# A change to a kernel

A Trainium2 kernel in raw Bass. Each change is traced through the code before it is run; then its result is given, and at the end why.

## The inputs

From the reference program:

~~~python
kernel_name = 'mk_gnn_ffn_d2_gnn_r8_99e1e2'
~~~

The reference program's inputs, by name, type and shape:

~~~text
x: float32 [1250, 512]
src: int32 [20000]
dst: int32 [20000]
L0_gnn_W: float32 [512, 1536]
L0_ffn_gate_w: float32 [512, 8]
L0_ffn_w1: float32 [8, 512, 256]
L0_ffn_w2: float32 [8, 256, 256]
L0_ffn_w3: float32 [8, 256, 512]
L0_ffn_n1: float32 [8, 256]
L0_ffn_n2: float32 [8, 256]
L1_gnn_W: float32 [512, 512]
L1_gnn_b: float32 [512]
L1_gnn_gamma: float32 [512]
L1_gnn_beta: float32 [512]
L1_ffn_w_gating: float32 [512, 6]
L1_ffn_gamma: float32 [512]
L1_ffn_w1: float32 [6, 512, 256]
L1_ffn_w2: float32 [6, 256, 512]
~~~

## The kernel

This version passes the check below. Parts that the changes do not touch are left out, as marked.

~~~python
import math
from contextlib import ExitStack
import concourse.bass as bass
from concourse import mybir
F32 = mybir.dt.float32
BF16 = mybir.dt.bfloat16
I32 = mybir.dt.int32
U32 = mybir.dt.uint32
U16 = mybir.dt.uint16
ALU = mybir.AluOpType
ACT = mybir.ActivationFunctionType
X_AXIS = mybir.AxisListType.X
N, E = 1250, 20000
P, T = 125, 10
D, C = 512, 4
HEADS, DH = 8, 64
# ... lines 17 to 29 left out
TM = 128
E0, H0, K0 = 8, 256, 2
MT0 = (K0 * N + E0 * (TM - 1)) // TM
E1, H1 = 6, 256
MT1 = (N + E1 * (TM - 1)) // TM
LANES = 3
LN_EPS, RMS_EPS, GATE_EPS = 1e-5, 1e-6, 1e-9
# ... lines 37 to 40 left out
KPIECES = ((0, 417), (417, 834), (834, N))
PAIRS = HEADS // 2
# ... lines 43 to 50 stand in the diff
def gnn_moe_kernel(nc, x, src, dst, L0_gnn_W, L0_ffn_gate_w, L0_ffn_w1, L0_ffn_w2, L0_ffn_w3,
                   L0_ffn_n1, L0_ffn_n2, L1_gnn_W, L1_gnn_b, L1_gnn_gamma, L1_gnn_beta,
# ... lines 53 to 61 stand in the diff
            return ctx.enter_context(nc.sbuf_tensor(name, shape, dt))
        def sem(name):
            return ctx.enter_context(nc.semaphore(name))
        X = sb("X", [P, T, D])
        XN = sb("XN", [P, T, D])
        XT = sb("XT", [128, C, N])
        R_W = sb("R_W", [128, 6144])
        R_B = sb("R_B", [128, 22500])
        R_A = sb("R_A", [128, 7680])
# ... lines 71 to 93 left out
        zero_rows = R_B[:, 17000:17512]
# ... lines 95 to 99 left out
        N1B = R_W[:, 0:2048]
        N2B = R_W[:, 2048:4096]
# ... lines 102 to 106 left out
        rowsA, rowsAT, hid1, norm1, norm1T = (ring(0, 512, 3), ring(1536, 512, 2), ring(2560, 256, 2),
                                              ring(3072, 256, 3), ring(3840, 256, 2))
        hid2, norm2, norm2T, madeA = ring(4352, 256, 2), ring(4864, 256, 2), ring(5376, 256, 2), ring(5888, 512, 3)
# ... lines 110 to 123 left out
        rows = [R_A[0:P, D * n:D * n + D] if n < 12 else R_B[0:P, D * (n - 12):D * (n - 12) + D]
                for n in range(K0 * T)]
        count_rows = [R_B[0:P, 14308 + N * k:14308 + N * k + N] for k in range(5)]
        ident = sb("ident", [128, 128])
# ... lines 128 to 144 left out
        mv = sb("mv", [128, T, 2])
        rstd = sb("rstd", [128, T])
        half_pow = sb("half_pow", [128, T])
        before = sb("before", [128, 128])
        ones = sb("ones", [128, 128])
        gate_w = sb("gate_w", [128, C, 8])
        logits = R_A[0:P, 6900:6980].rearrange("p (a b) -> p a b", a=10)
        top = R_A[0:P, 6980:7060].rearrange("p (a b) -> p a b", a=10)
        top_i = R_A[0:P, 7060:7140].bitcast(U32).rearrange("p (a b) -> p a b", a=10)
        pick = R_A[0:P, 7140:7160].rearrange("p (a b) -> p a b", a=10)
        iota8 = sb("iota8", [P, 8])
        iotaT = sb("iotaT", [1, MT0])
        mask = R_A[0:P, 7160:7400].rearrange("p (a b c) -> p a b c", a=3, b=10)
        place = R_A[0:128, 7400:7480].rearrange("p (a b) -> p a b", a=10)
        cnt = sb("cnt", [128, 5, 8])
        cnt_i = sb("cnt_i", [128, 8], I32)
        owner = R_B[0:1, 12288:12288 + 8 * MT0].rearrange("p (t e) -> p t e", e=8)
        owner_f = sb("owner_f", [1, MT0])
        owner_i = sb("owner_i", [1, MT0], I32)
        slot_f = sb("slot_f", [P, 2, T])
        slot = sb("slot", [P, 2, T], I32)
        gates = sb("gates", [P, 4, T])
        sq = [R_B[:, 12544 + H0 * k:12544 + H0 * k + H0] for k in range(LANES)]
        ssum = sb("ssum", [128, LANES])
        rms = sb("rms", [128, LANES])
# ... lines 170 to 176 stand in the diff
            packed_out unpacked_out ct_made ln_made ln_masked
            ct_turned ct_moved counts_out0 counts_out1
            dve_chain ln_stat ln_rstd xn_made xt_turned xt_moved
# ... lines 180 to 186 stand in the diff
            hg_stat hg_rstd hg_shift hg_gelu
            unit_rms xg_made gate1_in w1b_in w2b_in gam_in log1_made g1_step g1_exp rank1_made deg_out_made
# ... lines 189 to 191 left out
        s = {n: sem(n) for n in names.split()}
        rows_in = [sem(f"rows_in{k}") for k in range(T)]
# ... lines 194 to 199 stand in the diff
        logs_out = [s["logs_out0"], s["logs_out1"]]
        xs_in = [s["xs_in0"], s["xs_in1"], s["xs_in2"]]
        y_out = [s["y_out0"], s["y_out1"], s["y_out2"]]
        G0 = MT0 // LANES
        @block.sync
        def _(sp):
# ... lines 206 to 208 left out
            sp.dma_start(X[112:P, :, :], x_rows[112:P]).then_inc(S("x_in"), 16)
            for k in range(5):
                sp.dma_start(X[0:112, 2 * k:2 * k + 2, :], x_rows[0:112, 2 * k:2 * k + 2, :])\
                  .then_inc(count_rows_in[k], 16)
            for part, done in ((1, S("w_in")), (0, S("wq_in")), (2, S("wq_in"))):
                sp.dma_start(Wqkv[:, :, part * D:part * D + D],
                             L0_gnn_W[:, part * D:part * D + D].rearrange("(c p) n -> p c n", c=C)).then_inc(done, 16)
            def move(dest, source, done):
                for a, z in SHARES:
                    sp.dma_start(dest[a:z], source[a:z]).then_inc(done, 16)
# ... lines 219 to 228 stand in the diff
                move(logs_d[:, b * P:b * P + P].rearrange("(i p) d -> p i d", p=P), ln_stage[b % 2], logs_out[b % 2])
            def load_logs(i):
                if i > 1:
                    sp.wait_ge(S("z_made"), 6 * PAIRS * (i - 1))
                move(LNB[i % 2], logs_d[i * P:i * P + P, :], logs_in[i % 2])
            for done in logs_out:
                sp.wait_ge(done, 16 * T)
            load_logs(0)
# ... lines 237 to 243 stand in the diff
                move(count_rows[i % 5], counts_d[i * P:i * P + P, :], count_rows_in[i % 5])
            load_logs(2)
            load_logs(3)
            sp.wait_ge(S("deg_out_made"), T)
            for e in range(E0):
                sp.dma_start(W3E[:, e, :].rearrange("p (c n) -> p c n", c=2),
# ... lines 250 to 264 stand in the diff
                    if wait is not None:
                        sp.wait_ge(turned, wait)
                    sp.dma_start(xs[k][:, :], slots[bass.ds(t * TM, TM), :]).then_inc(ins[k], 16)
                def store(t, k, g):
                    sp.wait_ge(moved, g * LANES + k + 1)
                    sp.dma_start(made[bass.ds(t * TM, TM), :], ys[k][:, :]).then_inc(outs[k], 16)
# ... lines 271 to 276 left out
                        store(g * LANES + k, k, g)
                if meanwhile is not None:
# ... lines 279 to 297 stand in the diff
                if t == 4:
                    load_counts()
# ... lines 300 to 303 left out
            sp.wait_ge(S("y_made"), MT0)
            sp.wait_ge(rows_in[T - 1], 16 * K0)
            move(CS_C, counts_d[2 * C * P:N, :].rearrange("(i p) d -> p i d", p=P), S("counts_in2"))
            for v, dest in ((L1_gnn_b, BIAS), (L1_gnn_gamma, GAMMA), (L1_gnn_beta, BETA)):
                sp.dma_start(dest, v.partition_broadcast(128)).then_inc(S("vec_in"), 16)
            sp.wait_ge(S("agg_made"), 1)
            for e in range(E1):
# ... lines 311 to 317 stand in the diff
            for e in range(E1):
                sp.dma_start(W2B[:, e, :].rearrange("p (c n) -> p c n", c=2),
                             L1_ffn_w2[e].rearrange("(c p) n -> p c n", c=2)).then_inc(S("w2b_in"), 16)
            sp.wait_ge(S("rows1_out"), 16 * T)
            mix_loads(slots1_d, made1_d, MT1 // LANES, xs_in, S("z_turned"), y_out, S("yy_moved"))
            for i in range(T):
# ... lines 324 to 330 stand in the diff
            pe.wait_ge(S("idx_step"), 5)
# ... lines 332 to 344 left out
            def count_tile(k, first, last):
                pe.matmul(bank(0, P, 512), oh_dst[:, k, :], oh_src[:, k, 0:512], start=first, stop=last,
                          skip_group_check=True)
# ... lines 348 to 435 left out
            def route(i, n_exp):
                for c in range(C):
                    ins = pe.matmul(bank(2, P, n_exp, 8 * i), XT[:, c, i * P:i * P + P],
                                    gate_w[:, c, 0:n_exp], start=c == 0, stop=c == C - 1,
                                    skip_group_check=True)
                return ins
            def row_turner(made0, n0, source, n_exp=0):
                def turn_row(i):
# ... lines 444 to 449 left out
                    if n_exp and i:
                        pe.wait_ge(S("xt_moved"), n0 + i)
                        route(i - 1, n_exp)
                return turn_row
            def turn_rows(made0, n0, source, n_exp=0):
                turn_row = row_turner(made0, n0, source, n_exp)
                for i in range(T):
                    turn_row(i)
            pe.wait_ge(S("ct_moved"), 3 * T)
            pe.wait_ge(S("qkv_moved"), 32)
# ... lines 460 to 467 stand in the diff
            def scores(u, thirds):
                i, j = u // PAIRS, u % PAIRS
                for t in thirds:
                    a, z = KPIECES[t]
                    g = 3 * u + t
                    for h in range(2):
                        r = DH * h
                        above_zero(pe, S("z_made"), 2 * (g - 2) + h + 1 if g > 1 else 0)
                        pe.matmul(bank(2 * h + g % 2, P, z - a), QT[r:r + DH, j, i * P:i * P + P],
                                  KT[r:r + DH, j, a:z], start=True, stop=True).then_inc(S("s_made"), 1)
            def turn_weights(u):
                for b in range(BLOCKS):
                    n = ring_at(u, b)
                    release_ring(n - 3)
                    for k in range(4):
                        h, kt = (4 * b + k) // T, (4 * b + k) % T
                        pe.wait_ge(S("p_made"), 2 * u + h + 1)
                        ins = pe.transpose(bank(4 + n % 3, P, P, k * P), SC[u % 2][h][:, kt * P:kt * P + P],
                                           ident[0:P, 0:P])
                    ins.then_inc(S("p_turned"), 1)
            def weigh_values(u):
# ... lines 489 to 494 stand in the diff
                    for h in range(2):
# ... lines 496 to 499 left out
                ins.then_inc(S("o_made"), 1)
            def turn_output(u):
                pe.wait_ge(S("ot_moved"), u + 1)
                above_zero(pe, S("x_added"), 2 * u)
                pe.transpose(bank(7, P, 128, 256), OT[u % 2], ident[:, :]).then_inc(S("ot_turned"), 1)
            scores(0, (0, 1, 2))
# ... lines 506 to 533 stand in the diff
                for c in range(n):
                    ins = pe.transpose(bank(bk, 128, rows_, c * rows_), source[:, c * 128:c * 128 + 128],
# ... lines 536 to 664 left out
        def _(act):
# ... lines 666 to 690 left out
            def move_projected(n):
                b = bank(5 + n % 3)
                act.wait_ge(S("qkv_made"), n + 1)
                if n < 24:
                    part, j, (a, z) = 1 - n // 12, n % 4, PIECES[n // 4 % 3]
                    act.activation((KT if part else QT)[:, j, a:z], b[:, 0:z - a], ACT.Copy,
                                   scale=1.0 if part else DH ** -0.5).then_inc(S("qkv_moved"), 1)
# ... lines 698 to 738 left out
            def row_mover(n0):
                def move_row(i):
                    act.wait_ge(S("xt_turned"), n0 + i + 1)
                    act.activation(XT[:, :, i * P:i * P + P],
# ... lines 743 to 752 stand in the diff
                               scale=-1.0, accum_out=den[:, 2 * (u % 2) + h:2 * (u % 2) + h + 1])\
                   .then_inc(S("p_made"), 1)
            def move_block(u, b):
                act.wait_ge(S("p_turned"), BLOCKS * u + b + 1)
                above_zero(act, S("o_made"), u - 1)
# ... lines 758 to 763 stand in the diff
                act.activation(OT[u % 2], bank(7, 128, P), ACT.Copy).then_inc(S("ot_moved"), 1)
            move_projected(32)
# ... lines 766 to 782 stand in the diff
                act.wait_ge(S("xs_turned"), t + 1)
                above_zero(act, S("h1_made"), t - 1)
                act.activation(rowsAT[t % 2], bank(t % 2), ACT.Copy).then_inc(S("xs_moved"), 1)
            def first_gelu(t):
                act.wait_ge(S("h1_made"), t + 1)
                above_zero(act, S("n1_made"), t - 1)
                act.activation(hid1[t % 2], bank(2, TM, H0), ACT.Gelu).then_inc(S("g1_made"), 1)
# ... lines 790 to 851 left out
        def _(pool):
            c = [0]
            def link(ins):
                c[0] += 1
                ins.then_inc(S("pool_chain"), 1)
                pool.wait_ge(S("pool_chain"), c[0])
# ... lines 858 to 862 left out
            link(pool.iota(tile_off[:, :], [[P, T]], base=0, channel_multiplier=0,
                           allow_small_or_imprecise_dtypes=True))
# ... lines 865 to 868 left out
            pool.iota(span_tmp[:, 0, :], [[1, 2], [2, 80]], base=0, channel_multiplier=0,
                      allow_small_or_imprecise_dtypes=True)
            pool.iota(span_tmp[:, 1, :], [[1, 2], [2, 80]], base=int(BIG), channel_multiplier=0,
# ... lines 872 to 885 stand in the diff
                link(pool.tensor_scalar(r, mv[0:P, i, 1:2], 1.0, LN_EPS, ALU.mult, ALU.add))
                if scale is None:
                    pool.tensor_tensor(r, r, half_pow[0:P, 0:1], ALU.pow).then_inc(made, 1)
                else:
                    link(pool.tensor_tensor(r, r, half_pow[0:P, 0:1], ALU.pow))
# ... lines 891 to 904 stand in the diff
            pool.tensor_tensor(inv_in[:, :], inv_in[:, :], half_pow[0:P, :], ALU.pow)
            pool.tensor_tensor(inv_out[:, :], inv_out[:, :], half_pow[0:P, :], ALU.pow).then_inc(S("degi_made"), 1)
            def inverse_rms(k, squares, n, made):
                pool.wait_ge(squares, n)
                pool.tensor_tensor(rms[:, k:k + 1], ssum[:, k:k + 1], half_pow[:, 0:1], ALU.pow).then_inc(made, 1)
# ... lines 910 to 914 left out
            for k in range(LANES):
                pool.wait_ge(y_out[k], 16 * (MT0 // LANES))
            pool.wait_ge(S("y_made"), MT0)
            for i in range(T + 4):
                if i > 3:
                    n = i - 4
                    rstd_tile(S("ln_stat"), 2 * T + n + 1, n, inv_out[:, n:n + 1], S("ln_rstd"))
                for k in range(K0 if i < T else 0):
                    pool.indirect_dma_start(rows[K0 * i + k], None, made0_d,
                                            bass.IndirectOffsetOnAxis(ap=slot[:, k, i:i + 1], axis=0))\
                        .then_inc(rows_in[i], 16)
# ... lines 926 to 932 stand in the diff
                pool.tensor_tensor(q, q, half_pow[0:P, 0:1], ALU.pow).then_inc(S("unit_rms"), 1)
# ... lines 934 to 951 left out
        def _(dve):
            c = [0]
            def link(ins):
                c[0] += 1
                ins.then_inc(S("dve_chain"), 1)
                dve.wait_ge(S("dve_chain"), c[0])
# ... lines 958 to 996 left out
            link(dve.tensor_reduce(ctl_f[:, T:T + 1], bank(7, 1, T, 336), X_AXIS, ALU.min))
            dve.tensor_copy(ctl[:, 0:T + 1], ctl_f[:, 0:T + 1]).then_inc(S("ctl_ready"), 1)
# ... lines 999 to 1014 stand in the diff
                    dve.wait_ge(S("x_in"), 16)
                if i % 2 == 0:
                    dve.wait_ge(count_rows_in[i // 2], 16)
                c[0] += 1
                summed[i] = c[0]
                dve.bn_stats(stats[0:P, i, :], X[:, i, :]).then_inc(S("dve_chain"), 1)
            def first_moments(i):
                dve.wait_ge(S("dve_chain"), summed[i])
                dve.bn_aggr(mv[0:P, i, :], stats[0:P, i, :]).then_inc(S("ln_stat"), 1)
# ... lines 1024 to 1136 left out
            def inverse_den(u):
# ... lines 1138 to 1142 left out
                dve.scalar_tensor_tensor(rden[:, two], neg_max[:, two], -0.1 * NEG, rden[:, two],
                                         ALU.is_lt, ALU.mult).then_inc(S("rden_made"), 1)
            def add_output(u):
                i, j = u // PAIRS, u % PAIRS
                dve.wait_ge(S("ot_turned"), u + 1)
                dve.wait_ge(S("rden_made"), 2 * u + 2)
                for h in range(2):
                    xa = X[:, i, (2 * j + h) * DH:(2 * j + h) * DH + DH]
# ... lines 1151 to 1156 stand in the diff
                   .then_inc(S("deg_out_made"), 1)
            for done in counts_out:
# ... lines 1159 to 1185 stand in the diff
                link(ins)
# ... lines 1187 to 1210 stand in the diff
                for i in range(1, T):
                    link(dve.tensor_tensor(place[:, i, :], place[:, i - 1, :], tot[:, i - 1, :], ALU.add))
                link(dve.tensor_tensor(cnt[:, 0, :], place[:, T - 1, :], tot[:, T - 1, :], ALU.add))
                link(dve.tensor_scalar(cnt_i[:, :], cnt[:, 0, :], float(TM - 1), None, ALU.add))
                link(dve.tensor_scalar(cnt_i[:, :], cnt_i[:, :], 7, None, ALU.logical_shift_right))
                link(dve.tensor_copy(cnt[:, 1, :], cnt_i[:, :]))
                link(dve.memset(cnt[:, 4, :], 1.0))
                link(dve.tensor_tensor_scan(cnt[:, 2, :], cnt[:, 4, :], cnt[:, 1, :], 0.0, ALU.mult, ALU.add))
                link(dve.tensor_tensor(cnt[:, 3, :], cnt[:, 2, :], cnt[:, 1, :], ALU.subtract))
                link(dve.tensor_scalar(cnt[:, 3, :], cnt[:, 3, :], float(TM), None, ALU.mult))
                link(dve.tensor_tensor(place[0:P, :, :], place[0:P, :, :],
                                       bank(3, P, 8 * T).rearrange("p (i e) -> p i e", e=8), ALU.add))
                link(dve.tensor_tensor(place[0:P, :, :], place[0:P, :, :],
                                       cnt[0:P, 3:4, :].to_broadcast([P, T, 8]), ALU.add))
                for k, m in enumerate(masks):
                    link(dve.tensor_tensor(logits[:, :, :], m, place[0:P, :, :], ALU.mult))
                    link(dve.tensor_reduce(slot_f[:, k, :], logits[:, :, :], X_AXIS, ALU.add))
                    link(dve.tensor_copy(slot[:, k, :], slot_f[:, k, :]))
                link(dve.tensor_tensor(owner[:, 0:tiles, :], iotaT[:, 0:tiles].unsqueeze(2).to_broadcast([1, tiles, 8]),
                                       cnt[0:1, 2:3, :].to_broadcast([1, tiles, 8]), ALU.is_ge))
                link(dve.tensor_reduce(owner_f[:, 0:tiles], owner[:, 0:tiles, :], X_AXIS, ALU.add))
# ... lines 1232 to 1239 stand in the diff
                hidden_of[t] = dve.value_load(owner_i[0:1, t:t + 1], min_val=0, max_val=E0 - 1) * H0
                dve.wait_ge(S("g1_made"), t + 1)
# ... lines 1242 to 1277 left out
            def add_rows(i, n, gate, nth):
                dve.scalar_tensor_tensor(X[:, i, :], rows[n], gate, X[:, i, :],
# ... lines 1280 to 1286 stand in the diff
                dve.wait_ge(rows_in[i], 16 * K0)
                for k in range(K0):
# ... lines 1289 to 1302 left out
            def scale_shift(j):
# ... lines 1304 to 1307 left out
                dve.scalar_tensor_tensor(HG[j % 3], HG[j % 3], rstd[0:P, j:j + 1], BETA[0:P, :],
                                         ALU.mult, ALU.add).then_inc(S("hg_shift"), 1)
            def add_layer(j):
                dve.wait_ge(S("hg_gelu"), j + 1)
# ... lines 1312 to 1318 stand in the diff
                dve.wait_ge(S("unit_rms"), j + 1)
                dve.wait_ge(S("xn_made"), 2 * T + j + 1)
# ... lines 1321 to 1323 left out
                dve.scalar_tensor_tensor(XN[:, j, :], XM[j], inv_out[:, j:j + 1], GAM1[0:P, :],
                                         ALU.mult, ALU.mult).then_inc(S("xg_made"), 1)
# ... lines 1326 to 1381 left out
def kernel(**inputs):
# ... lines 1383 to 1388 left out
    for name in _INS:
        a = _np.ascontiguousarray(inputs[name])
        arrays[f"in_{name}_dram"] = a
        args.append(nc.dram_tensor(f"in_{name}_dram", a.shape, _mybir.dt.from_np(a.dtype), kind="ExternalInput").ap())
    for i, (shape, dtype) in enumerate(_OUTS):
        dt = _mybir.dt.from_np(_np.dtype(dtype))
        args.append(nc.dram_tensor(f"out_{i}_dram", shape, dt, kind="ExternalOutput").ap())
# ... lines 1396 to 1398 left out
~~~

## The check

Each version is built for the chip and then run in the instruction-level simulator with its race detector on. The run must end, and the outputs must be finite and agree with the reference within bounds. A version can fail by a data race, a semaphore race, a deadlock, NaN or inf, wrong values, a read of memory that it has not written, or a refusal by the build. The simulator fills memory that was never written with NaN and refuses most reads of bytes that still belong to an earlier tile.

## Change 1, to the kernel above

~~~diff
--- before.py
+++ after.py
@@ -43,8 +43,21 @@
 UNITS = T * PAIRS
 BLOCKS = 5
 ACT_BLOCKS, DVE_BLOCKS = (0, 1, 3), (2, 4)
+CAP = 1280
+ZEROED = E0 * CAP // TM + MT0 - K0 * N // TM
+STATS_AT, ROWS_AT, LOGITS_AT, RANKS_AT = 5, 6, 7, 8
+RING = []
+for _u in range(UNITS):
+    RING += [(_u, _b) for _b in range(BLOCKS)]
+    if _u >= ROWS_AT and (_u - ROWS_AT) % PAIRS == 0:
+        RING.append(("row", (_u - ROWS_AT) // PAIRS))
+RING.append(("row", T - 1))
+RING_AT = {entry: n for n, entry in enumerate(RING)}
 def ring_at(u, b):
-    return BLOCKS * u + b
+    return RING_AT[(u, b)]
+def tile_at(u, first):
+    i = (u - first) // PAIRS
+    return i if u >= first and (u - first) % PAIRS == 0 and i < T else None
 def above_zero(eng, sem, value):
     if not (isinstance(value, int) and value <= 0):
         eng.wait_ge(sem, value)
@@ -53,9 +66,9 @@
                    L1_ffn_w_gating, L1_ffn_gamma, L1_ffn_w1, L1_ffn_w2, out):
     counts_d = nc.dram_tensor("counts_d", (N, N), F32).ap()
     logs_d = nc.dram_tensor("logs_d", (N, N), F32).ap()
-    slots0_d = nc.dram_tensor("slots0_d", (MT0 * TM, D), F32).ap()
+    slots0_d = nc.dram_tensor("slots0_d", (ZEROED * TM, D), F32).ap()
     slots1_d = nc.dram_tensor("slots1_d", (MT1 * TM, D), F32).ap()
-    made0_d = nc.dram_tensor("made0_d", (MT0 * TM, D), F32).ap()
+    made0_d = nc.dram_tensor("made0_d", (ZEROED * TM, D), F32).ap()
     made1_d = nc.dram_tensor("made1_d", (MT1 * TM, D), F32).ap()
     with ExitStack() as ctx:
         def sb(name, shape, dt=F32):
@@ -170,7 +183,11 @@
         ps = ctx.enter_context(nc.psum_tensor("ps", [128, 8 * 512], F32))
         def bank(b, rows=128, cols=512, off=0):
             return ps[0:rows, 512 * b + off:512 * b + off + cols]
-        normed = [XN[:, i, :] for i in range(T)]
+        XR = [R_A[0:P, 5000 + D * k:5000 + D * k + D] for k in range(3)]
+        counted = sb("counted", [126, 2, 8])
+        work = sb("work", [P, 2, 8])
+        base_f = sb("base_f", [1, MT0])
+        base_i = sb("base_i", [1, MT0], I32)
         names = """x_in edges_in w_in wq_in wg_in consts zero_made zeros_out
             idx_step idx_turned span_step diag_made span_sums ctl_sums ctl_ready
             win_made hot slots_free gen_win gen_hot gen_free gen_step
@@ -180,7 +197,8 @@
             qkv_made qkv_moved s_made z_made p_made p_turned pt_moved_a pt_moved_v o_made ot_moved ot_turned
             rden_made x_added x_stored
             gate_in w1e_in w2e_in w3e_in nrm_in log_made mask_made rank_made gen_fold
-            slot_made gate_step gate_exp rows_out xs_in0 xs_in1 xs_in2 xs_turned xs_moved h1_made g1_made
+            picked rank_taken count_made rows_out0 rows_out1 rows_out2
+            slot_made gate_step gate_exp xs_in0 xs_in1 xs_in2 xs_turned xs_moved h1_made g1_made
             ss_made rms_made n1_made h1_turned h1_moved h2_made g2_made ss2_made
             rms2_made h2_scaled n2_made h2_turned h2_moved y_made y_moved y_out0 y_out1 y_out2
             counts_in0 counts_in1 counts_in2 logs_out0 logs_out1 vec_in hs_made agg_made agt_moved hg_made hg_biased
@@ -194,6 +212,7 @@
         def S(n):
             return s[n]
         block = ctx.enter_context(nc.Block())
+        rows_out = [s["rows_out0"], s["rows_out1"], s["rows_out2"]]
         count_rows_in = [sem(f"count_rows_in{k}") for k in range(5)]
         logs_in = [sem("logs_in0"), sem("logs_in1")]
         counts_out = [s["counts_out0"], s["counts_out1"]]
@@ -219,10 +238,12 @@
             sp.dma_start(gate_w[:, :, :], L0_ffn_gate_w.rearrange("(c p) n -> p c n", c=C)).then_inc(S("gate_in"), 16)
             sp.wait_ge(S("zero_made"), 1)
             sp.wait_ge(S("wq_in"), 32)
-            for d, n in ((slots0_d, MT0), (slots1_d, MT1)):
-                sp.dma_start(d.rearrange("(t p) d -> p t d", p=TM),
-                             zero_rows.unsqueeze(1).to_broadcast([TM, n, D])).then_inc(S("zeros_out"), 16)
+            def zero_tiles(d, a, z):
+                sp.dma_start(d[a * TM:z * TM, :].rearrange("(t p) d -> p t d", p=TM),
+                             zero_rows.unsqueeze(1).to_broadcast([TM, z - a, D])).then_inc(S("zeros_out"), 16)
+            zero_tiles(slots1_d, 0, MT1)
             for b in range(T):
+                zero_tiles(slots0_d, 9 * b, min(9 * b + 9, ZEROED))
                 sp.wait_ge(S("ct_moved"), 3 * b + 3)
                 move(counts_d[:, b * P:b * P + P].rearrange("(i p) d -> p i d", p=P), stage[b % 2], counts_out[b % 2])
                 sp.wait_ge(S("ln_masked"), b + 1)
@@ -237,7 +258,7 @@
             load_logs(1)
             for done in counts_out:
                 sp.wait_ge(done, 16 * T)
-            sp.wait_ge(S("zeros_out"), 32)
+            sp.wait_ge(S("zeros_out"), 16 * (T + 1))
             for i in range(T):
                 if i > 4:
                     sp.wait_ge(S("deg_out_made"), i - 4)
@@ -250,15 +271,18 @@
                              L0_ffn_w3[e].rearrange("(c p) n -> p c n", c=2)).then_inc(S("w3e_in"), 16)
             for i in range(4, T):
                 load_logs(i)
-            sp.wait_ge(S("x_added"), T * HEADS)
+            sp.wait_ge(S("s_made"), 6 * UNITS)
             for e in range(E0):
                 sp.dma_start(W1E[:, e, :].rearrange("p (c n) -> p c n", c=C),
                              L0_ffn_w1[e].rearrange("(c p) n -> p c n", c=C)).then_inc(S("w1e_in"), 16)
-            for n_, dest in ((L0_ffn_n1, N1B), (L0_ffn_n2, N2B)):
-                sp.dma_start(dest, n_.rearrange("e h -> (e h)").partition_broadcast(128)).then_inc(S("nrm_in"), 16)
+            sp.wait_ge(S("z_made"), 6 * UNITS)
             for e in range(E0):
                 sp.dma_start(W2E[:, e, :].rearrange("p (c n) -> p c n", c=2),
                              L0_ffn_w2[e].rearrange("(c p) n -> p c n", c=2)).then_inc(S("w2e_in"), 16)
+            sp.wait_ge(S("o_made"), UNITS)
+            for n_, dest in ((L0_ffn_n1, N1B), (L0_ffn_n2, N2B)):
+                sp.dma_start(dest, n_.rearrange("e h -> (e h)").partition_broadcast(128)).then_inc(S("nrm_in"), 16)
+            sp.wait_ge(S("ot_turned"), UNITS)
             sp.dma_start(WG, L1_gnn_W.rearrange("(c p) n -> p c n", c=C)).then_inc(S("wg_in"), 16)
             def mix_loads(slots, made, groups, ins, turned, outs, moved, meanwhile=None):
                 def load(t, k, wait):
@@ -279,19 +303,23 @@
                     meanwhile()
                 for k in range(LANES):
                     store((groups - 1) * LANES + k, k, groups - 1)
-            sp.wait_ge(S("log_made"), 1)
+            sp.wait_ge(S("log_made"), T)
             for done in counts_out:
                 sp.wait_ge(done, 16 * T)
             move(CS_A, counts_d[0:C * P, :].rearrange("(i p) d -> p i d", p=P), S("counts_in0"))
-            sp.wait_ge(S("rows_out"), 16 * K0 * T)
+            sp.wait_ge(S("slot_made"), 1)
+            for k in range(3):
+                sp.wait_ge(rows_out[k], 16 * K0 * len(range(k, T, 3)))
+            base = {}
             def load_counts():
                 move(CS_B, counts_d[C * P:2 * C * P, :].rearrange("(i p) d -> p i d", p=P), S("counts_in1"))
             def load_rows0(t):
                 above_zero(sp, S("xs_turned"), t - 2)
-                sp.dma_start(rowsA[t % 3], slots0_d[t * TM:t * TM + TM, :]).then_inc(xs_in[t % 3], 16)
+                base[t] = sp.value_load(base_i[0:1, t:t + 1], min_val=0, max_val=(ZEROED - 1) * TM)
+                sp.dma_start(rowsA[t % 3], slots0_d[bass.ds(base[t], TM), :]).then_inc(xs_in[t % 3], 16)
             def store_rows0(t):
                 sp.wait_ge(S("y_moved"), t + 1)
-                sp.dma_start(made0_d[t * TM:t * TM + TM, :], madeA[t % 3]).then_inc(y_out[t % 3], 16)
+                sp.dma_start(made0_d[bass.ds(base[t], TM), :], madeA[t % 3]).then_inc(y_out[t % 3], 16)
             for t in range(MT0 + 2):
                 if t < MT0:
                     load_rows0(t)
@@ -311,7 +339,6 @@
                 sp.dma_start(W1B[:, e, :].rearrange("p (c n) -> p c n", c=C),
                              L1_ffn_w1[e].rearrange("(c p) n -> p c n", c=C)).then_inc(S("w1b_in"), 16)
             sp.dma_start(GAM1, L1_ffn_gamma.partition_broadcast(128)).then_inc(S("gam_in"), 16)
-            sp.wait_ge(S("log_made"), 1)
             sp.dma_start(gate_w[:, :, 0:E1], L1_ffn_w_gating.rearrange("(c p) n -> p c n", c=C))\
               .then_inc(S("gate1_in"), 16)
             sp.wait_ge(S("agg_made"), 3 * C)
@@ -324,7 +351,7 @@
                 sp.wait_ge(S("x_stored"), i + 1)
                 move(out[P * i:P * i + P, :], X[:, i, :], S("out_done"))
             sp.wait_ge(S("out_done"), 32 * T)
-            sp.wait_ge(S("zeros_out"), 32)
+            sp.wait_ge(S("zeros_out"), 16 * (T + 1))
         @block.tensor
         def _(pe):
             pe.wait_ge(S("consts"), 1)
@@ -460,8 +487,10 @@
             def release_ring(n):
                 if n < 0:
                     return
-                u, b = n // BLOCKS, n % BLOCKS
-                if b in ACT_BLOCKS:
+                u, b = RING[n]
+                if u == "row":
+                    pe.wait_ge(S("xt_moved"), T + b + 1)
+                elif b in ACT_BLOCKS:
                     pe.wait_ge(S("pt_moved_a"), 3 * u + ACT_BLOCKS.index(b) + 1)
                 else:
                     pe.wait_ge(S("pt_moved_v"), 2 * u + DVE_BLOCKS.index(b) + 1)
@@ -489,6 +518,10 @@
                 j = u % PAIRS
                 above_zero(pe, S("ot_moved"), u)
                 above_zero(pe, S("x_added"), 2 * u)
+                if tile_at(u + 1, LOGITS_AT) is not None:
+                    pe.wait_ge(S("picked"), tile_at(u + 1, LOGITS_AT) + 1)
+                if tile_at(u + 1, RANKS_AT) is not None:
+                    pe.wait_ge(S("rank_taken"), tile_at(u + 1, RANKS_AT) + 1)
                 for b in range(BLOCKS):
                     release_ring(ring_at(u, b))
                 for kt in range(T):
@@ -506,28 +539,51 @@
             for n in range(32, 34):
                 project(n)
             pe.wait_ge(S("qkv_moved"), 34)
-            for u in range(UNITS + 2):
+            def turn_normed_row(i):
+                n = RING_AT[("row", i)]
+                release_ring(n - 3)
+                pe.wait_ge(S("xn_made"), T + i + 1)
+                for c in range(C):
+                    ins = pe.transpose(bank(4 + n % 3, 128, P, c * P), XR[i % 3][:, c * 128:c * 128 + 128],
+                                       ident[0:P, 0:P])
+                ins.then_inc(S("xt_turned"), 1)
+            def route_tile(i):
+                if i == 0:
+                    pe.wait_ge(S("gate_in"), 16)
+                pe.wait_ge(S("xt_moved"), T + i + 1)
+                for c in range(C):
+                    ins = pe.matmul(bank(7, P, E0, 128), XT[:, c, i * P:i * P + P], gate_w[:, c, 0:E0],
+                                    start=c == 0, stop=c == C - 1, skip_group_check=True)
+                ins.then_inc(S("log_made"), 1)
+            def rank_tile(i):
+                pe.wait_ge(S("mask_made"), i + 1)
+                pe.matmul(bank(7, 126, 8, 136), before[0:126, 0:126], counted[:, i % 2, :], start=True, stop=True,
+                          skip_group_check=True).then_inc(S("rank_made"), 1)
+            for u in range(UNITS - PAIRS + RANKS_AT + 1):
                 if u + 1 < UNITS:
                     scores(u + 1, (0, 1))
-                if u >= 2:
+                if 2 <= u < UNITS + 2:
                     turn_output(u - 2)
+                if tile_at(u, LOGITS_AT) is not None:
+                    route_tile(tile_at(u, LOGITS_AT))
+                if tile_at(u, RANKS_AT) is not None:
+                    rank_tile(tile_at(u, RANKS_AT))
                 if u < UNITS:
                     turn_weights(u)
+                if tile_at(u, ROWS_AT) is not None:
+                    turn_normed_row(tile_at(u, ROWS_AT))
                 if u + 1 < UNITS:
                     scores(u + 1, (2,))
                 if 1 <= u <= UNITS:
                     weigh_values(u - 1)
-            pe.wait_ge(S("x_added"), T * HEADS)
             def rank(mask_sem, mask_v, m, made):
                 pe.wait_ge(mask_sem, mask_v)
                 pe.matmul(bank(3, P, 8 * T), before[0:P, 0:P], m, start=True, stop=True)
                 pe.matmul(bank(3, 128, 8 * T, 128), ones[0:P, :], m, start=True, stop=True,
                           skip_group_check=True).then_inc(made, 1)
-            pe.wait_ge(S("gate_in"), 16)
-            turn_rows(T, T, normed, E0)
-            pe.wait_ge(S("xt_moved"), 2 * T)
-            route(T - 1, E0).then_inc(S("log_made"), 1)
-            rank(S("mask_made"), 3, mask[:, 2, :, :].rearrange("p i e -> p (i e)"), S("rank_made"))
+            pe.wait_ge(S("rank_taken"), T)
+            pe.matmul(bank(6, 1, 8), ident[0:126, 125:126], counted[:, T % 2, :], start=True, stop=True)\
+              .then_inc(S("count_made"), 1)
             pe.wait_ge(S("slot_made"), 1)
             pe.wait_ge(S("w1e_in"), 16 * E0)
             def turn_lane(k, bk, source, n, turned, rows_=TM):
@@ -743,10 +799,6 @@
                                    bank(i % 2, 128, C * P).rearrange("p (c n) -> p c n", c=C), ACT.Copy)\
                        .then_inc(S("xt_moved"), 1)
                 return move_row
-            def move_rows(n0):
-                move_row = row_mover(n0)
-                for i in range(T):
-                    move_row(i)
             def exponential(u, h):
                 act.wait_ge(S("z_made"), 6 * u + 5 + h)
                 act.activation(SC[u % 2][h], SC[u % 2][h], ACT.Exp, bias=neg_max[:, 2 * (u % 2) + h:2 * (u % 2) + h + 1],
@@ -758,6 +810,12 @@
                 act.activation(PT[u % 2][:, 4 * b:4 * b + 4, :],
                                bank(4 + ring_at(u, b) % 3, P, 4 * P).rearrange("p (i n) -> p i n", n=P),
                                ACT.Copy).then_inc(S("pt_moved_a"), 1)
+            def move_normed_row(i):
+                n = RING_AT[("row", i)]
+                act.wait_ge(S("xt_turned"), T + i + 1)
+                act.activation(XT[:, :, i * P:i * P + P],
+                               bank(4 + n % 3, 128, C * P).rearrange("p (c n) -> p c n", c=C), ACT.Copy)\
+                   .then_inc(S("xt_moved"), 1)
             def move_output(u):
                 act.wait_ge(S("o_made"), u + 1)
                 above_zero(act, S("ot_turned"), u - 1)
@@ -766,17 +824,18 @@
             exponential(0, 0)
             exponential(0, 1)
             move_projected(33)
-            for u in range(UNITS + 1):
+            for u in range(UNITS - PAIRS + ROWS_AT + 1):
                 if u < UNITS:
                     for b in ACT_BLOCKS:
                         move_block(u, b)
+                if tile_at(u, ROWS_AT) is not None:
+                    move_normed_row(tile_at(u, ROWS_AT))
                 if u + 1 < UNITS:
                     exponential(u + 1, 0)
-                if u >= 1:
+                if 1 <= u <= UNITS:
                     move_output(u - 1)
                 if u + 1 < UNITS:
                     exponential(u + 1, 1)
-            move_rows(T)
             act.wait_ge(S("gate_step"), 1)
             act.activation(gates[:, 0, :], gates[:, 0, :], ACT.Exp).then_inc(S("gate_exp"), 1)
             def move_tile(t):
@@ -872,14 +931,14 @@
                       allow_small_or_imprecise_dtypes=True)
             link(pool.iota(spans[:, 0:2], [[P, 2]], base=0, channel_multiplier=P,
                            allow_small_or_imprecise_dtypes=True))
-            pool.affine_select(out=before[:, :], in_=ones[:, :], compare_op=ALU.is_gt, fill=0.0, base=0,
-                               pattern=[[1, 128]], channel_multiplier=-1)
+            link(pool.affine_select(out=before[:, :], in_=ones[:, :], compare_op=ALU.is_gt, fill=0.0, base=0,
+                                    pattern=[[1, 128]], channel_multiplier=-1))
+            pool.affine_select(out=before[:, :], in_=before[:, :], compare_op=ALU.not_equal, fill=1.0, base=-125,
+                               pattern=[[0, 128]], channel_multiplier=1)
+            link(pool.iota(counted[:, 0, :], [[CAP, 8]], base=0, channel_multiplier=0,
+                           allow_small_or_imprecise_dtypes=True))
             pool.affine_select(out=ident[:, :], in_=ident[:, :], compare_op=ALU.not_equal, fill=1.0, base=0,
                                pattern=[[-1, 128]], channel_multiplier=1).then_inc(S("consts"), 1)
-            def rstd_all(waited, n, eps, made):
-                pool.wait_ge(waited, n)
-                link(pool.tensor_scalar(rstd[0:P, :], mv[0:P, :, 1], 1.0, eps, ALU.mult, ALU.add))
-                pool.tensor_tensor(rstd[0:P, :], rstd[0:P, :], half_pow[0:P, :], ALU.pow).then_inc(made, 1)
             def rstd_tile(waited, n, i, scale, made):
                 r = rstd[0:P, i:i + 1]
                 pool.wait_ge(waited, n)
@@ -891,14 +950,32 @@
                     pool.tensor_tensor(r, r, scale, ALU.mult).then_inc(made, 1)
             for i in range(T):
                 rstd_tile(S("ln_stat"), i + 1, i, None, S("ln_rstd"))
-            rstd_all(S("ln_stat"), 2 * T, LN_EPS, S("ln_rstd"))
-            pool.wait_ge(S("slot_made"), 1)
-            pool.wait_ge(S("zeros_out"), 32)
-            pool.wait_ge(S("xn_made"), 2 * T)
-            for k in range(K0):
-                for i in range(T):
+            def masks_of(i):
+                pool.wait_ge(S("picked"), i + 1)
+                above_zero(pool, S("rank_taken"), i)
+                for k in range(K0):
+                    ins = pool.tensor_scalar(mask[:, k, i, :], iota8[:, :], pick[:, i, k:k + 1], None, ALU.is_equal)
+                link(ins)
+                pool.tensor_tensor(counted[0:P, i % 2, :], mask[:, 0, i, :], mask[:, 1, i, :], ALU.add)\
+                    .then_inc(S("mask_made"), 1)
+            def slots_for(i):
+                pool.wait_ge(S("rank_taken"), i + 1)
+                for k in range(K0):
+                    ins = pool.tensor_tensor(work[:, k, :], mask[:, k, i, :], counted[0:P, (i + 1) % 2, :], ALU.mult)
+                link(ins)
+                link(pool.tensor_tensor(work[:, :, 0:4], work[:, :, 0:4], work[:, :, 4:8], ALU.add))
+                link(pool.tensor_tensor(work[:, :, 0:2], work[:, :, 0:2], work[:, :, 2:4], ALU.add))
+                link(pool.tensor_tensor(slot_f[:, :, i:i + 1], work[:, :, 0:1], work[:, :, 1:2], ALU.add))
+                link(pool.tensor_copy(slot[:, :, i], slot_f[:, :, i]))
+                if i == 0:
+                    pool.wait_ge(S("zeros_out"), 16 * (T + 1))
+                for k in range(K0):
                     pool.indirect_dma_start(slots0_d, bass.IndirectOffsetOnAxis(ap=slot[:, k, i:i + 1], axis=0),
-                                            XN[:, i, :], None).then_inc(S("rows_out"), 16)
+                                            XR[i % 3], None).then_inc(rows_out[i % 3], 16)
+            for i in range(T):
+                rstd_tile(S("ln_stat"), T + i + 1, i, None, S("ln_rstd"))
+                masks_of(i)
+                slots_for(i)
             pool.wait_ge(S("deg_out_made"), T)
             link(pool.tensor_scalar(inv_in[:, :], deg_in[:, :], 1.0, None, ALU.max))
             link(pool.tensor_scalar(inv_out[:, :], deg_out[:, :], 1.0, None, ALU.max))
@@ -926,7 +1003,7 @@
             def next_norms(j):
                 rstd_tile(S("ln_stat"), 3 * T + j + 1, j, None, S("ln_rstd"))
                 r, q = rstd[0:P, j:j + 1], inv_out[:, j:j + 1]
-                pool.wait_ge(S("ln_rstd"), T + 1 + T + j + 1)
+                pool.wait_ge(S("ln_rstd"), 3 * T + j + 1)
                 link(pool.tensor_tensor(q, mv[0:P, j, 1:2], r, ALU.mult))
                 link(pool.tensor_tensor(q, q, r, ALU.mult))
                 link(pool.tensor_scalar(q, q, 1.0, LN_EPS, ALU.mult, ALU.add))
@@ -999,16 +1076,6 @@
             def row_stats(source, i):
                 link(dve.bn_stats(stats[0:P, i, :], source[:, i, :]))
                 dve.bn_aggr(mv[0:P, i, :], stats[0:P, i, :]).then_inc(S("ln_stat"), 1)
-            def layer_norm_rows(n, source, scale=None):
-                dve.wait_ge(S("ln_rstd"), n)
-                for i in range(T):
-                    if scale is None:
-                        dve.tensor_scalar(XN[:, i, :], source[:, i, :], mv[0:P, i, 0:1], rstd[0:P, i:i + 1],
-                                          ALU.subtract, ALU.mult).then_inc(S("xn_made"), 1)
-                    else:
-                        link(dve.tensor_scalar(XN[:, i, :], source[:, i, :], mv[0:P, i, 0:1], rstd[0:P, i:i + 1],
-                                               ALU.subtract, ALU.mult))
-                        scale(i)
             summed = {}
             def first_stats(i):
                 if i == 0:
@@ -1151,6 +1218,38 @@
                     dve.scalar_tensor_tensor(xa, bank(7, P, DH, 256 + h * DH),
                                              rden[:, 2 * (u % 2) + h:2 * (u % 2) + h + 1], xa,
                                              ALU.mult, ALU.add).then_inc(S("x_added"), 1)
+            def normed_row(i):
+                dve.wait_ge(S("ln_rstd"), T + i + 1)
+                above_zero(dve, rows_out[i % 3], 16 * K0 * (i // 3))
+                dve.tensor_scalar(XR[i % 3], X[:, i, :], mv[0:P, i, 0:1], rstd[0:P, i:i + 1],
+                                  ALU.subtract, ALU.mult).then_inc(S("xn_made"), 1)
+            def pick_two(i):
+                link(dve.tensor_copy(logits[:, i, :], bank(7, P, E0, 128)))
+                link(dve.max(top[:, i, :], logits[:, i, :]))
+                link(dve.max_index(top_i[:, i, :], top[:, i, :], logits[:, i, :]))
+                dve.tensor_copy(pick[:, i, :], top_i[:, i, 0:2]).then_inc(S("picked"), 1)
+            def take_ranks(i):
+                dve.tensor_copy(counted[:, (i + 1) % 2, :], bank(7, 126, 8, 136)).then_inc(S("rank_taken"), 1)
+            def take_counts():
+                dve.wait_ge(S("count_made"), 1)
+                link(dve.tensor_scalar(cnt_i[0:1, :], bank(6, 1, 8), float(TM - 1), None, ALU.add))
+                link(dve.tensor_scalar(cnt_i[0:1, :], cnt_i[0:1, :], 7, None, ALU.logical_shift_right))
+                link(dve.tensor_copy(cnt[0:1, 0, :], cnt_i[0:1, :]))
+                link(dve.scalar_tensor_tensor(cnt[0:1, 1, :], iota8[0:1, :], -float(CAP // TM), cnt[0:1, 0, :],
+                                              ALU.mult, ALU.add))
+                link(dve.memset(cnt[0:1, 4, :], 1.0))
+                link(dve.tensor_tensor_scan(cnt[0:1, 2, :], cnt[0:1, 4, :], cnt[0:1, 1, :], 0.0, ALU.mult, ALU.add))
+                link(dve.tensor_scalar(cnt[0:1, 3, :], cnt[0:1, 1, :], -float(TM), float(CAP), ALU.mult, ALU.add))
+                link(dve.tensor_tensor(owner, iotaT[:, :].unsqueeze(2).to_broadcast([1, MT0, 8]),
+                                       cnt[0:1, 2:3, :].to_broadcast([1, MT0, 8]), ALU.is_ge))
+                link(dve.tensor_reduce(owner_f[:, :], owner, X_AXIS, ALU.add))
+                link(dve.tensor_scalar(owner_f[:, :], owner_f[:, :], float(E0 - 1), None, ALU.min))
+                link(dve.tensor_copy(owner_i[:, :], owner_f[:, :]))
+                link(dve.tensor_tensor(owner, owner, cnt[0:1, 3:4, :].to_broadcast([1, MT0, 8]), ALU.mult))
+                link(dve.tensor_reduce(base_f[:, :], owner, X_AXIS, ALU.add))
+                link(dve.scalar_tensor_tensor(base_f[:, :], iotaT[:, :], float(TM), base_f[:, :], ALU.mult, ALU.add))
+                dve.tensor_copy(base_i[:, :], base_f[:, :]).then_inc(S("slot_made"), 1)
+                dve.wait_ge(S("slot_made"), 1)
             def out_degree(i):
                 dve.wait_ge(count_rows_in[i % 5], 32 * (i // 5) + 48)
                 dve.tensor_reduce(deg_out[:, i:i + 1], count_rows[i % 5], X_AXIS, ALU.add)\
@@ -1159,27 +1258,42 @@
                 dve.wait_ge(done, 16 * T)
             for t in range(3):
                 negate_scores(0, t)
-            for u in range(UNITS + 2):
+            for u in range(UNITS - PAIRS + RANKS_AT + 1):
                 if u + 1 < UNITS:
                     negate_scores(u + 1, 0)
                     negate_scores(u + 1, 1)
                 if u < UNITS:
                     move_block(u, DVE_BLOCKS[0])
-                if u >= 2:
+                if tile_at(u, LOGITS_AT) is not None:
+                    dve.wait_ge(S("log_made"), tile_at(u, LOGITS_AT) + 1)
+                if tile_at(u, RANKS_AT) is not None:
+                    dve.wait_ge(S("rank_made"), tile_at(u, RANKS_AT) + 1)
+                if 2 <= u < UNITS + 2:
                     add_output(u - 2)
+                if tile_at(u, STATS_AT) is not None:
+                    dve.wait_ge(S("x_added"), 2 * (u - 1))
+                    row_stats(X, tile_at(u, STATS_AT))
+                if tile_at(u, ROWS_AT) is not None:
+                    normed_row(tile_at(u, ROWS_AT))
+                if tile_at(u, LOGITS_AT) is not None:
+                    pick_two(tile_at(u, LOGITS_AT))
+                if tile_at(u, RANKS_AT) is not None:
+                    take_ranks(tile_at(u, RANKS_AT))
                 if u < UNITS:
                     inverse_den(u)
                 if u + 1 < UNITS:
                     negate_scores(u + 1, 2)
                 if u < UNITS:
                     move_block(u, DVE_BLOCKS[1])
-                if u < T:
-                    out_degree(u)
-                elif u % PAIRS == 2 and u >= T + PAIRS:
-                    for i in (range(u // PAIRS) if u == T + PAIRS else (u // PAIRS - 1,)):
-                        dve.wait_ge(S("x_added"), (i + 1) * HEADS)
-                        row_stats(X, i)
-            dve.wait_ge(S("x_added"), T * HEADS)
+                if u % 2 == 0 and u < 2 * T:
+                    out_degree(u // 2)
+            take_counts()
+            iota_b = iota8[:, :].unsqueeze(1).to_broadcast([P, T, 8])
+            dve.tensor_tensor(gates[:, 0, :], top[:, :, 1], top[:, :, 0], ALU.subtract).then_inc(S("gate_step"), 1)
+            dve.wait_ge(S("gate_exp"), 1)
+            link(dve.tensor_scalar(gates[:, 1, :], gates[:, 0, :], 1.0, None, ALU.add))
+            link(dve.reciprocal(gates[:, 2, :], gates[:, 1, :]))
+            link(dve.tensor_tensor(gates[:, 3, :], gates[:, 0, :], gates[:, 2, :], ALU.mult))
             def two_best():
                 for i in range(T):
                     ins = dve.max(top[:, i, :], logits[:, i, :])
@@ -1187,24 +1301,6 @@
                 for i in range(T):
                     ins = dve.max_index(top_i[:, i, :], top[:, i, :], logits[:, i, :])
                 link(ins)
-            row_stats(X, T - 1)
-            layer_norm_rows(T + 1, X)
-            dve.wait_ge(S("log_made"), 1)
-            link(dve.tensor_copy(logits[:, :, :], bank(2, P, 8 * T).rearrange("p (i e) -> p i e", e=8)))
-            two_best()
-            link(dve.tensor_copy(pick[:, :, :], top_i[:, :, 0:2]))
-            dve.tensor_tensor(gates[:, 0, :], top[:, :, 1], top[:, :, 0], ALU.subtract).then_inc(S("gate_step"), 1)
-            iota_b = iota8[:, :].unsqueeze(1).to_broadcast([P, T, 8])
-            for k in range(K0):
-                dve.tensor_tensor(mask[:, k, :, :], iota_b, pick[:, :, k:k + 1].to_broadcast([P, T, 8]),
-                                  ALU.is_equal).then_inc(S("mask_made"), 1)
-            dve.wait_ge(S("mask_made"), 2)
-            dve.tensor_tensor(mask[:, 2, :, :], mask[:, 0, :, :], mask[:, 1, :, :], ALU.add)\
-               .then_inc(S("mask_made"), 1)
-            dve.wait_ge(S("gate_exp"), 1)
-            link(dve.tensor_scalar(gates[:, 1, :], gates[:, 0, :], 1.0, None, ALU.add))
-            link(dve.reciprocal(gates[:, 2, :], gates[:, 1, :]))
-            link(dve.tensor_tensor(gates[:, 3, :], gates[:, 0, :], gates[:, 2, :], ALU.mult))
             def slots_of(masks, tiles, experts, made):
                 tot = bank(3, 128, 8 * T, 128).rearrange("p (i e) -> p i e", e=8)
                 link(dve.memset(place[:, 0, :], 0.0))
@@ -1232,8 +1328,6 @@
                 link(dve.tensor_scalar(owner_f[:, 0:tiles], owner_f[:, 0:tiles], float(experts - 1), None, ALU.min))
                 dve.tensor_copy(owner_i[:, 0:tiles], owner_f[:, 0:tiles]).then_inc(made, 1)
                 dve.wait_ge(made, 1)
-            dve.wait_ge(S("rank_made"), 1)
-            slots_of([mask[:, 0, :, :], mask[:, 1, :, :]], MT0, E0, S("slot_made"))
             dve.wait_ge(S("nrm_in"), 32)
             hidden_of = {}
             def first_squares(t):
@@ -1280,7 +1374,7 @@
                                          ALU.mult, ALU.add).then_inc(S("rows_added"), 1)
                 dve.wait_ge(S("rows_added"), nth)
             def rows_over_root(i):
-                dve.wait_ge(S("ln_rstd"), T + 1 + i + 1)
+                dve.wait_ge(S("ln_rstd"), 2 * T + i + 1)
                 dve.tensor_scalar(HS[i], X[:, i, :], mv[0:P, i, 0:1], rstd[0:P, i:i + 1],
                                   ALU.subtract, ALU.mult).then_inc(S("hs_made"), 1)
             for i in range(T):
@@ -1312,7 +1406,7 @@
                 link(dve.tensor_tensor(X[:, j, :], X[:, j, :], HG[j % 3], ALU.add))
                 row_stats(X, j)
             def unit_rows(j):
-                dve.wait_ge(S("ln_rstd"), T + 1 + T + j + 1)
+                dve.wait_ge(S("ln_rstd"), 3 * T + j + 1)
                 dve.tensor_scalar(XM[j], X[:, j, :], mv[0:P, j, 0:1], rstd[0:P, j:j + 1],
                                   ALU.subtract, ALU.mult).then_inc(S("xn_made"), 1)
             def scaled_rows(j):
~~~

### Trace

**Step 1. The hunks in order.**
- Constants: CAP, ZEROED, the `RING` table of (u, b) and row entries, `ring_at`, `tile_at`.
- DRAM: `slots0_d` and `made0_d` grow to ZEROED tiles.
- SBUF: `XR` (R_A 5000 to 6536), `counted`, `work`, `base_f`, `base_i`; `normed` goes.
- Semaphores: `picked`, `rank_taken`, `count_made`, `rows_out0..2`.
- SP: zeroing split into T+1 DMAs; weight loads wait on `s_made`, `z_made`, `o_made`, `ot_turned`; rows are addressed by `base_i`.
- PE: `release_ring` by table; row turns on banks 4 to 6; logits and ranks in bank 7; the count in bank 6.
- ACT: `move_normed_row` replaces `move_rows`.
- Pool: `before` gets a row of ones; per-tile masks, slots and scatters.
- DVE: per-tile stats, rows, picks and ranks; `take_counts`; `out_degree` is now called at `u % 2 == 0 and u < 2 * T`; later `ln_rstd` counts change.

**Step 2. Constants and zeroing.** MT0 = 3516 // 128 = 27 and K0*N // TM = 19, so ZEROED = 80 + 27 - 19 = 88. `zero_tiles` covers 0..9, 9..18, and last 81..88, plus slots1: 11 DMAs, 176 increments, equal to `16 * (T + 1)`. Do the bases stay inside? With at least 20 tiles used, t = 26 past the end gives 80 + 6 = tile 86, below 88. In range.

**Step 3. Rank arithmetic.** `before[p, j]` is 1 for j > p, and row 125 becomes all ones. Output m is therefore the sum of earlier rows plus `counted[125]`, which starts at 1280e; output row 125 is the new running total. `take_ranks(i)` writes `counted[:, (i + 1) % 2, :]`, and `masks_of(i+1)` overwrites only rows 0:125 after `slots_for(i)` has read them, through `link`. After tile 9 the total lies in index 0 = T % 2, which the count matmul reads through `ident[0:126, 125:126]`. `take_counts` subtracts 10e from the tile count. These values agree.

**Step 4. Ring.** Rows 0..8 follow the blocks of u = 6, 10, ..., 38 and row 9 comes last, n = 209, bank 6. PE runs `turn_weights(u)` and then `turn_normed_row`, which matches the table. For row 0 at u = 6, n = 35; release of n - 3 = 32 is block (6, 2), which DVE moves before `normed_row`. The count matmul in bank 6 comes after `route_tile(9)`, whose `xt_moved` wait of 20 covers the read of row 9. No conflict here.

**Step 5. Bank 7.** Does `route_tile` write while DVE reads? `turn_output(u-2)` waits `x_added` 2(u-2), so older adds are done; DVE waits `log_made` before `add_output(u-2)`. PE's next write, `weigh_values(u-1)`, waits `picked`, and in the rank case `rank_taken`. For tile 9, at u = 43, `xt_moved` 20 follows `xn_made` 20, which follows the last add. The PSUM rule on bank sharing is kept.

**Step 6. XR reuse.** `normed_row(i)` waits `rows_out[i % 3]` at 32*(i // 3), so all scatters of that slot have landed. With one semaphore per slot, only the earlier tiles of that slot can fill the count. What else lives at R_A 5000 during attention is in lines left out.

**Step 7. The moved `out_degree`.** Before, `if u < T: out_degree(u)` ran tile i at unit i. Now `if u % 2 == 0 and u < 2 * T: out_degree(u // 2)` runs tile i at unit 2i, at the end of the DVE iteration. Which waits go with `deg_out_made`? On SP, in stream order:
- `load_logs(0)`, `load_logs(1)`;
- for i in 0..9: `if i > 4: sp.wait_ge(S("deg_out_made"), i - 4)`, then the counts move;
- `load_logs(2)`, `load_logs(3)`;
- `sp.wait_ge(S("deg_out_made"), T)`, the W3E loads, then `load_logs(4)` onward.

By hand: i = 5 needs 1 (DVE u = 0), i = 6 needs 2 (u = 2), i = 7 needs 3 (u = 4), i = 8 needs 4 (u = 6), i = 9 needs 5, from `out_degree(4)` at the end of u = 8. So SP issues `load_logs(2)` only after DVE finishes most of u = 8.

**Step 8. When are logs of row tile 2 needed?** Units map by `i, j = u // PAIRS, u % PAIRS`, so unit 8 is i = 2. DVE begins iteration u = 7 with `negate_scores(u + 1, 0)`, that is unit 8. It needs `LNB[0]` holding logs of tile 2, since `load_logs` frees that buffer by `z_made` counts of 24 per row tile, and `z_made` is what score processing increments. The body of `negate_scores` is left out, so the literal wait on `logs_in[0]` is not printed; but the value is required and the DMA's only completion signal is `logs_in`.

At u = 7 DVE therefore blocks for `load_logs(2)`. SP is blocked at `deg_out_made` >= 5, while only `out_degree(0..3)` at u = 0, 2, 4, 6 have run: value 4. `out_degree(4)` sits behind the blocked instruction on the DVE queue, which the Trainium skill describes as strict FIFO. Neither side can advance.

Does the old schedule escape? There `out_degree(4)` ran at u = 4 and `out_degree(9)` at u = 9, ahead of unit 8's need at u = 7 and unit 16's at u = 15. Yes.

**Step 9. A second instance.** `load_logs(4)` follows `deg_out_made` >= 10, now reached at u = 18, while unit 16 is negated at u = 15. The same cycle would close there too, by a wider margin.

**Step 10. Remaining places.** The later `ln_rstd` counts drop one aggregate for T tile increments: 2T + i + 1 and 3T + j + 1, matching the pool's order. `rows_out[k]` totals 32 * len(range(k, T, 3)), matching SP. `load_rows0` runs after `slot_made`, so `base_i` is written before it is loaded. Nothing fails earlier than step 8.

**Step 11. Weighing.** The routing, bank 7 and ring changes hold on the printed lines. The spread-out `out_degree` forms a cycle: DVE at u = 7 needs logs of tile 2, SP needs five degree reductions first, and the fifth is at u = 8. It does not depend on timing. The only reservation is the unseen wait inside `negate_scores`; without it there would be an unordered read instead. The forecast is a deadlock early in attention, before any row scatter completes.

Verdict before the run: it deadlocks (chance of passing: 4 in 100).

### Result

The version deadlocked.

~~~text
DeadlockException: Deadlock detected!
simulate(): machine quiescent with 24 timeline(s) still parked — deadlock:
  core 0 I-10953: parked on SemWait { wait: SyncWait { sync_type: semaphore, id: 160, ant_name: Some("picked"), wait_mode: sem_ge_imm, wait_value: Some(1), wait_reg: None }, receive_overhead_ns: 35 }
  core 0 I-14852: parked on SemWait { wait: SyncWait { sync_type: semaphore, id: 250, ant_name: Some("logs_in0"), wait_mode: sem_ge_imm, wait_value: Some(64), wait_reg: None }, receive_overhead_ns: 11 }
  core 0 I-169: parked on SemWait { wait: SyncWait { sync_type: semaphore, id: 219, ant_name: Some("deg_out_made"), wait_mode: sem_ge_imm, wait_value: Some(5), wait_reg: None }, receive_overhead_ns: 0 }
[cut]
~~~

## Trying a fix

Steps 7 to 9 found this fault. I-14852 waits for `logs_in0` at 64, the second 32 on that buffer, from `load_logs(2)`; I-169 waits for `deg_out_made` at 5. I-10953, waiting for `picked` at 1, is PE held behind DVE's `pick_two(0)`. Restoring one reduction per unit breaks both cycles.

~~~diff
--- before.py
+++ after.py
@@ -1286,6 +1286,6 @@
                 if u < UNITS:
                     move_block(u, DVE_BLOCKS[1])
-                if u % 2 == 0 and u < 2 * T:
-                    out_degree(u // 2)
+                if u < T:
+                    out_degree(u)
             take_counts()
             iota_b = iota8[:, :].unsqueeze(1).to_broadcast([P, T, 8])
~~~

`out_degree(4)` now ends u = 4, ahead of unit 8's scores at u = 7, and `out_degree(9)` ends u = 9, ahead of unit 16's at u = 15. No count or space changes. The remaining risk is a fault hidden behind the early stop: the row ring, the bank 7 handovers, or an overlap of `XR` or the earlier weight loads with regions whose lines are left out. The printed waits make a pass likely. Chance of passing: 87 in 100.

The patched version passed the check.

The run confirms that restoring `if u < T:` cures the deadlock; the patched version was not run on a chip. It gives up only the spreading of `out_degree` over every second unit. SP's order around `load_logs(2)` and `load_logs(4)` was another place to mend. One reading is false: PE stops earlier, in `scores(8, (2,))`, which needs `z_made` 49 against 48. The `picked` wait is Pool's, in `masks_of(0)`.

## Why change 1 failed

The deciding rule comes from the code: a queue blocked on a wait cannot run the later instruction that would satisfy it. In the earlier kernel `if u < T:` put `out_degree(4)` at u = 4, before DVE needed row tile 2's logs. The Trainium skill calls VectorE's queue strict FIFO, so a chip would hang too (not run).

The trace in hindsight. The forecast was right, by the right cause. Steps 7 and 8 decided it, and they hold. Step 8 rested on the left-out body of `negate_scores`; the message's `logs_in0` wait settles that doubt, and step 11's alternative of an unordered read falls away. Step 6's doubt about what else lives at R_A 5000 stayed open in the failing run, which stopped first; the patched version keeps `XR` there and passed.

Step 9's second cycle, at `load_logs(4)`, would be real in the failing version. The patched version does not have it: its ten reductions are done at u = 9, against a need at u = 15.

To carry over. When a change moves a producer later in one engine's loop, list every wait on its semaphore and check what else the waiting queue holds behind it, comparing the loop trip that satisfies the wait with the trip that first needs that later work.
